# A change to a kernel

A Trainium2 kernel in raw Bass. Each change is traced through the code before it is run; then its result is given, and at the end why.

## The inputs

From the reference program:

~~~python
kernel_name = 'mk_xattn_ffn_d1_seqx_r8_f9c058'
~~~

The reference program's inputs, by name, type and shape:

~~~text
x: float32 [16, 56, 128]
ctx_1024: float32 [16, 1500, 128]
mask_BxSxS2_bf1: bool [16, 56, 1500]
L0_xattn_Wq: float32 [16, 128, 64]
L0_xattn_Wk: float32 [16, 128, 64]
L0_xattn_Wv: float32 [16, 128, 64]
L0_xattn_Wo: float32 [1024, 128]
L0_ffn_ln1_w: float32 [128]
L0_ffn_ln2_w: float32 [128]
L0_ffn_wq: float32 [128, 128]
L0_ffn_wk: float32 [128, 64]
L0_ffn_wv: float32 [128, 64]
L0_ffn_wo: float32 [128, 128]
L0_ffn_router_w: float32 [128, 8]
L0_ffn_w_gate: float32 [8, 128, 448]
L0_ffn_w_up: float32 [8, 128, 448]
L0_ffn_w_down: float32 [8, 448, 128]
~~~

## The kernel

This version passes the check below. Parts that the changes do not touch are left out, as marked.

~~~python
from contextlib import ExitStack
import concourse.bass as bass
from concourse import mybir
ALU = mybir.AluOpType
ACT = mybir.ActivationFunctionType
AX_X = mybir.AxisListType.X
F32 = mybir.dt.float32
F32R = mybir.dt.float32r
BF16 = mybir.dt.bfloat16
I32 = mybir.dt.int32
U8 = mybir.dt.uint8
B, SQ, D = 16, 56, 128
SK = 1500
H, DH = 16, 64
KT = 125
NT = SK // KT
HALF = H // 2 * SQ
COLS = H * SQ
HP = H // 2
KV = 8
SMALL = 12
HA, DA, E, M = 16, 8, 8, 448
DUOS, WIDE = E // 2, 2 * M
# ... lines 24 to 31 stand in the diff
AW = 2 * (2 * DA + 2)
EARLY = 4
SPLIT_AT = (3, 6, 9)
RMS_EPS = 1e-6
SCALE_A = float(1.0 / DA ** 0.5)
PAIRS = B // 2
ROW2 = 64
ROWS = ROW2 + SQ
CH = 500
NCH = SK // CH
# ... lines 42 to 45 left out
HEADS_FOLD = 4
TILES, TR = 7, 128
MAIN, REST = 2 * SQ, 8
TILES_OF = (4, 3)
CHUNKS = TILES * NCH
UNITS = 2 * NT
SLOTS = 11
NP = 4
# ... lines 54 to 63 left out
TURN_BANKS = (0, 5)
def xattn_ffn_kernel(nc: bass.Bass, t, out):
    ctx, cross, attention, folding = ExitStack(), ExitStack(), ExitStack(), ExitStack()
    with ctx:
        def kept(name, shape, dtype=F32):
            return ctx.enter_context(nc.sbuf_tensor(name, shape, dtype))
        def sb(name, shape, dtype=F32):
            return cross.enter_context(nc.sbuf_tensor(name, shape, dtype))
        def early(name, shape, dtype=F32):
            return folding.enter_context(nc.sbuf_tensor(name, shape, dtype))
        def own(name, shape, dtype=F32):
            return attention.enter_context(nc.sbuf_tensor(name, shape, dtype))
        def sem(name):
            return ctx.enter_context(nc.semaphore(name))
        x_rows = kept("x_rows", [128, PAIRS, D])
        ident = kept("ident", [128, 128])
        stats = kept("stats", [128, PAIRS, 6])
        moments = kept("moments", [128, PAIRS, 2])
        nrm = kept("nrm", [128, 4, PAIRS])
        attn_w = {n: kept(f"attn_{n}", [D, D]) for n in ("q", "q_turned", "k", "k_turned", "v", "o")}
        router = kept("router", [D, E])
        ln_w = kept("ln_w", [D, 2])
        cos_t, sin_t = kept("cos_t", [D, ROW2]), kept("sin_t", [D, ROW2])
        head_sel = kept("head_sel", [D, HA])
        v_sel = kept("v_sel", [2 * SQ, D])
# ... lines 89 to 110 left out
        o_pair = sb("o_pair", [D, H, 128])
        w_q = early("w_q", [2 * DH, 2, HEADS_FOLD, D])
        w_k = early("w_k", [2 * DH, 2, HEADS_FOLD, D])
        xn = early("xn", [128, PAIRS, D])
        folding.close()
        p_rows |= {s: sb(f"p_rows{s}", [TR, SK]) for s in (7, 8, 9, 10)}
        cross.close()
        z = kept("z", [128, PAIRS, D])
        zn = kept("zn", [128, PAIRS, D])
        hT = kept("hT", [D, PAIRS * 128])
# ... lines 121 to 127 stand in the diff
        causal_f = own("causal_f", [SQ, COLS])
        causal = own("causal", [SQ, COLS], BF16)
        ident_b = own("ident_b", [SQ, ROWS], BF16)
        v_heads = own("v_heads", [2 * SQ, B, HA // 2, 2 * DA + 2])
        k_heads = [own(f"k_heads{i}", [D, HA, SQ]) for i in range(4)]
        att_max = own("att_max", [128, PAIRS, HA])
        att_inv = own("att_inv", [128, PAIRS, HA])
        ao = [own(f"ao{i}", [128, D]) for i in range(2)]
        aoT = [own(f"aoT{i}", [D, ROWS]) for i in range(2)]
        att = [own(f"att{i}", [128, HA, SQ]) for i in range(3)]
        attT = [own(f"attT{i}", [2 * SQ, HA // 2, ROWS]) for i in range(2)]
        attention.close()
        h_hi, h_lo = kept("h_hi", [D, PAIRS * 128], F32R), kept("h_lo", [D, PAIRS * 128], F32R)
        gates = kept("gates", [128, PAIRS, E])
        gate_max, gate_sum = kept("gate_max", [128, PAIRS]), kept("gate_sum", [128, PAIRS])
# ... lines 143 to 156 stand in the diff
        down_lo = [kept(f"down_lo{i}", [MT, NM, D], F32R) for i in range(2)]
        def bank(name):
            return ctx.enter_context(nc.psum_tensor(name, [128, 512], F32))
        scores = [bank(f"scores{i}") for i in range(2)]
        outT = [bank(f"outT{i}") for i in range(2)]
        pT = [bank(f"pT{i}") for i in range(2)]
        misc = [bank(f"misc{i}") for i in range(2)]
        bank = scores + outT + pT + misc
        s_x = sem("s_x")
        s_wqk, s_wvo, s_const = sem("s_wqk"), sem("s_wvo"), sem("s_const")
# ... lines 167 to 190 left out
        s_zn, s_hT, s_hT_sb = sem("s_zn"), sem("s_hT"), sem("s_hT_sb")
        s_qk, s_rope, s_v, s_v_sb = sem("s_qk"), sem("s_rope"), sem("s_v"), sem("s_v_sb")
        s_kh, s_att, s_att_sub, s_att_exp = sem("s_kh"), sem("s_att"), sem("s_att_sub"), sem("s_att_exp")
        s_attT, s_attT_sb, s_ao, s_ao_sb = sem("s_attT"), sem("s_attT_sb"), sem("s_ao"), sem("s_ao_sb")
        s_aoT, s_aoT_sb, s_wo, s_z = sem("s_aoT"), sem("s_aoT_sb"), sem("s_wo"), sem("s_z")
        s_zn2, s_h2, s_h_hi, s_h_lo = sem("s_zn2"), sem("s_h2"), sem("s_h_hi"), sem("s_h_lo")
        s_h2_sb = sem("s_h2_sb")
        s_logits, s_lmax, s_lexp, s_gates = sem("s_logits"), sem("s_lmax"), sem("s_lexp"), sem("s_gates")
        s_gT, s_gT_hi, s_gT_lo = sem("s_gT"), sem("s_gT_hi"), sem("s_gT_lo")
        s_up_raw, s_down_raw, s_sel = sem("s_up_raw"), sem("s_down_raw"), sem("s_sel")
# ... lines 201 to 214 stand in the diff
        def query_parts(tile, pair, k, two):
            g, folded = FOLD_ORDER[k], misc[k % 2][:, 0:HEADS_FOLD * ROWS].rearrange("p (h n) -> p h n", n=ROWS)
            rows = folded[:, :, ROW2 * two:ROW2 * two + SQ]
            whole = HEADS_FOLD if g < 3 else 2
            parts = [(tile[:, 2 * g:2 * g + whole // 2, 0:MAIN].rearrange("p t (h n) -> p t h n", h=2),
                      rows[:, 0:whole, :].rearrange("p (t h) n -> p t h n", h=2))]
            if g == 3:
                parts.append((tile[:, :, MAIN:TR].rearrange("p t (h n) -> p h t n", h=2),
                              rows[:, 2:4, :].rearrange("p h (t n) -> p h t n", n=REST)))
            return parts
        @block.sync
        def _(sp):
            sp.wait_ge(s_set, 1)
            for half in range(2):
                sp.dma_start(x_rows[ROW2 * half:ROW2 * half + SQ, :, :],
                             t["x"].rearrange("(t two) q d -> two q t d", two=2)[half]).then_inc(s_x, 16)
# ... lines 231 to 252 left out
            for k, name in enumerate(("wvT", "wo")):
# ... lines 254 to 271 left out
            for c, name in ((causal_f, "causal"), (rank_tri, "rank_tri"), (expert_sel_f, "expert_sel")):
                sp.dma_start(c[:], t[name]).then_inc(s_mixed, 16)
            for e in range(DUOS):
# ... lines 275 to 278 left out
            for c in range(2):
                sp.wait_ge(s_final, c + 1)
                for half in range(2):
                    sp.dma_start(out.rearrange("(t two) q d -> two q t d", two=2)[half][:, 4 * c:4 * c + 4],
                                 z[ROW2 * half:ROW2 * half + SQ, 4 * c:4 * c + 4, :]).then_inc(s_out, 16)
            sp.wait_ge(s_out, 64)
        @block.tensor
        def _(pe):
            banks = scores + outT
            def fold_weights(which, g):
                part, rows = g in (1, 2), slice(DH * (g >= 2), DH * (g >= 2) + DH)
                w1, w2 = (w_vo[:, 0], w_vo[:, 1]) if which else (w_q, w_k)
                if which:
# ... lines 292 to 296 left out
                o = misc[g % 2] if which else banks[g]
                for k in range(HEADS_FOLD):
                    mm = nc.tensor.matmul(o[:, k * D:(k + 1) * D], w1[rows, part, k, :], w2[rows, part, k, :],
                                          start=True, stop=True)
                mm.then_inc(s_fold, 1)
            def fold_queries(pair, k):
# ... lines 303 to 305 left out
                elif pair >= 2:
                    pe.wait_ge(s_y_add, pair - 1)
                for i in range(HEADS_FOLD):
                    mm = nc.tensor.matmul(misc[k % 2][:, i * ROWS:(i + 1) * ROWS], a_w[:, HEADS_FOLD * g + i, :],
                                          xnT[:, pair, 0:ROWS], start=True, stop=True)
                mm.then_inc(s_q, 1)
            def score(b, d):
                i, c, n = d // NCH, d % NCH, CHUNKS * b + d
                q, ks = b % 2, slice(c * CH, c * CH + CH)
# ... lines 315 to 324 left out
            def turn(b, u):
                half, j, n = u // NT, u % NT, UNITS * b + u
                if j == 0:
                    pe.wait_ge(s_p, TILES * b + (TILES_OF[0], TILES)[half])
                if n >= 2:
                    pe.wait_ge(s_p_lo, n - 1)
                for i in range(TILES_OF[half]):
                    slot = (TILES * b + TILES_OF[0] * half + i) % SLOTS
                    mm = nc.tensor.transpose(pT[n % 2][0:KT, i * TR:(i + 1) * TR], p_rows[slot][:, j * KT:(j + 1) * KT],
                                             ident[:])
                mm.then_inc(s_pT, 1)
            def weigh(n):
                b, u = n // UNITS, n % UNITS
                half, j, q, w = u // NT, u % NT, b % 2, n % NP
                vs, cols = slice(j * D, (j + 1) * D), TILES_OF[half] * TR
                o = outT[half][:, 0:cols]
                if u == 0:
                    pe.wait_ge(s_v_lo, 2 * (b + 1))
                if j == 0 and b:
                    pe.wait_ge(s_o, 2 * b - 1 + half)
# ... lines 345 to 348 left out
            def project(pair, k):
# ... lines 350 to 352 left out
                for h in range(HEADS_OUT * k, HEADS_OUT * (k + 1)):
                    mm = nc.tensor.matmul(misc[0][0:ROWS, 0:D], o_pair[:, h, 0:ROWS], b_w[:, h, :],
                                          start=(h == 0), stop=(h == H - 1))
                if k == len(PROJECT_AT) - 1:
                    mm.then_inc(s_y, 1)
            def step(b):
                last = b == B - 1
                for u in range(UNITS):
                    turn(b, u)
                    if u < CHUNKS and not last:
# ... lines 363 to 365 left out
                    if b == 0 and u in WEIGHTS_FOLD_AT:
                        fold_weights(1, WEIGHTS_FOLD_AT.index(u))
                    if b % 2 == 0 and b and u in PROJECT_AT:
                        project(b // 2 - 1, PROJECT_AT.index(u))
# ... lines 370 to 373 left out
                    if u == TURN_ROWS_AT and last:
                        turn_rows(0, s_zn, s_hT)
                    if u in QK_AT and last:
                        query_key(0, QK_AT.index(u))
            def turn_rows(c, done, sem_, at=None):
                for i in range(4 * c, 4 * c + 4):
                    pe.wait_ge(done, i + 1)
                    mm = nc.tensor.transpose(bank[TURN_BANKS[c] if at is None else at][:, i % 4 * 128:i % 4 * 128 + 128],
                                             zn[:, i, :], ident[:])
                mm.then_inc(sem_, 1)
            def query_key(c, k):
# ... lines 385 to 389 left out
                nc.tensor.matmul(bank[QK_BANKS[c][k]][:], attn_w[("k", "k_turned", "q", "q_turned")[k]][:],
# ... lines 391 to 394 left out
            for i in range(PAIRS):
                pe.wait_ge(s_xn, i + 1)
                mm = nc.tensor.transpose(pT[i // 4][:, (i % 4) * D:(i % 4) * D + D], xn[:, i, :], ident[:])
                if i % 4 == 3:
                    mm.then_inc(s_xT, 1)
# ... lines 400 to 409 left out
            def batch(tile, b):
                return tile[:, ROW2 * b:ROW2 * b + SQ]
            def values(c):
# ... lines 413 to 415 left out
                for b in range(8 * c, 8 * c + 8):
                    mm = nc.tensor.matmul(bank[6 + b // 4 % 2][0:2 * SQ, b % 4 * D:b % 4 * D + D],
                                          hT_twice[:, b, :], attn_w["v"][:], start=True, stop=True)
                    if b % 4 == 3:
                        mm.then_inc(s_v, 1)
            def attend(i):
# ... lines 422 to 426 left out
                for c in range(2):
                    nc.tensor.matmul(bank[2 * (i % 2) + c][0:ROWS, 0:HALF], ident_b[:],
                                     causal[:, c * HALF:(c + 1) * HALF], start=True, stop=False)
                for h in range(2):
                    b = 2 * i + h
                    pe.wait_ge(s_kh, b + 1)
                    for c in range(2):
                        mm = nc.tensor.matmul(bank[2 * (i % 2) + c][ROW2 * h:ROW2 * h + SQ, 0:HALF], batch(qT, b),
                                              k_heads[b % 4][:, HP * c:HP * (c + 1), :], start=False, stop=True)
                mm.then_inc(s_att, 1)
            def turn_attention(i):
# ... lines 438 to 440 left out
                for hp in range(HA // 2):
                    mm = nc.tensor.transpose(bank[4 + hp // 4][0:2 * SQ, hp % 4 * ROWS:hp % 4 * ROWS + ROWS],
                                             att[i % 3][0:ROWS, 2 * hp:2 * hp + 2, :], ident[0:ROWS, 0:ROWS])
                mm.then_inc(s_attT, 1)
            def weigh_values(i):
# ... lines 446 to 450 left out
                for hp in range(HA // 2):
                    mm = nc.tensor.matmul(bank[out_banks(i)[0]][0:ROWS, AW * hp:AW * (hp + 1)], attT[i % 2][:, hp, :],
                                          v_heads[:, 2 * i:2 * i + 2, hp, :], start=True, stop=True)
                mm.then_inc(s_ao, 1)
            def turn_output(i):
# ... lines 456 to 458 left out
                nc.tensor.transpose(bank[out_banks(i)[1]][:, 0:ROWS], ao[i % 2][0:ROWS, :], ident[0:ROWS, 0:ROWS]) \
                    .then_inc(s_aoT, 1)
            def project_output(i):
                pe.wait_ge(s_aoT_sb, i + 1)
                nc.tensor.matmul(bank[out_banks(i)[2]][0:ROWS, 128:256], aoT[i % 2][:], attn_w["o"][:],
# ... lines 464 to 469 left out
            for i in range(PAIRS + 1):
# ... lines 471 to 478 left out
                elif 1 < i < PAIRS:
# ... lines 480 to 491 left out
            for i in (PAIRS - 2, PAIRS - 1):
                project_output(i)
            for c in range(2):
                turn_rows(c, s_zn2, s_h2, 4 + c)
            for i in range(PAIRS):
                pe.wait_ge(s_h2_sb, i // 4 + 1)
                mm = nc.tensor.matmul(bank[6][0:ROWS, E * i:E * i + E], hT[:, 128 * i:128 * i + ROWS], router[:],
                                      start=True, stop=True)
            mm.then_inc(s_logits, 1)
# ... lines 501 to 514 stand in the diff
                if n % (2 * NM) == 0:
# ... lines 516 to 524 stand in the diff
                    nc.tensor.matmul(o, up_hi[e % 2][:, k, ms], columns(h_hi, half), start=True, stop=False)
                    nc.tensor.matmul(o, up_hi[e % 2][:, k, ms], columns(h_lo, half), start=False, stop=False)
                    nc.tensor.matmul(o, up_lo[e % 2][:, k, ms], columns(h_hi, half), start=False, stop=True) \
                        .then_inc(sem_, 1)
            def down(n):
# ... lines 530 to 544 stand in the diff
                mm.then_inc(s_moe, 1)
            hidden(0)
            hidden(1)
            pe.wait_ge(s_gates, 1)
            for i in range(PAIRS):
                mm = nc.tensor.transpose(bank[4 + i // 4][0:E, i % 4 * 128:i % 4 * 128 + ROWS], gates[0:ROWS, i, :],
                                         ident[0:ROWS, 0:ROWS])
                if i % 4 == 3:
                    mm.then_inc(s_gT, 1)
            hidden(2)
            spread_gates(0)
            hidden(3)
            for n in range(EARLY, STEPS + LAG_E):
                if EARLY <= n < STEPS:
                    hidden(n)
                if n >= LAG_E:
                    down(n - LAG_E)
                if n == STEPS + LAG_E - 2:
# ... lines 563 to 565 left out
        def _(act):
            banks = scores + outT
            def take_weights(which, g):
                act.wait_ge(s_fold, len(banks) + g + 1 if which else FOLD_ORDER.index(g) + 1)
                rows = slice(HEADS_FOLD * g, HEADS_FOLD * (g + 1))
                if which:
                    nc.scalar.copy(b_w[:, rows, :], misc[g % 2][:]).then_inc(s_folded, 1)
                else:
                    nc.scalar.activation(a_w[:, rows, :], banks[g][:], ACT.Copy, scale=-SCALE).then_inc(s_folded, 1)
            def split_keys(b, c):
                if c == 0:
                    act.wait_ge(s_raw_kT, 16 * (b + 1))
                ks = slice(c * KH, (c + 1) * KH)
                nc.scalar.copy(kT_hi[b % 2][:, ks], raw_kT[:, ks]).then_inc(s_kT_hi, 1)
            def split_values(b, c):
                if c == 0:
                    act.wait_ge(s_raw_v, 16 * (b + 1))
                vs = slice(c * VH, (c + 1) * VH)
                nc.scalar.copy(v_hi[b % 2][:, vs], raw_v[:, vs]).then_inc(s_v_hi, 1)
            def take_queries(pair, k):
                act.wait_ge(s_q, 4 * pair + k + 1)
                for two in range(2):
                    for part, (o, folded) in enumerate(query_parts(q_hi[two], pair, k, two)):
                        ins = nc.scalar.copy(o, folded)
# ... lines 590 to 596 left out
            def high_part(n):
# ... lines 598 to 601 left out
                nc.scalar.copy(p_hi[n % NP][:, 0:cols], pT[n % 2][0:KT, 0:cols]).then_inc(s_p_hi, 1)
            def take_output(b, half):
                act.wait_ge(s_pv, UNITS * b + NT * (half + 1))
                if b == 0 and half == 0:
                    act.wait_ge(s_o_set, 1)
                if b % 2 == 0 and b and half == 0:
                    act.wait_ge(s_y, b // 2)
                first, count, at = TILES_OF[0] * half, TILES_OF[half], ROW2 * (b % 2)
                rows = outT[half][:, 0:count * TR].rearrange("p (t n) -> p t n", n=TR)
                nc.scalar.copy(o_pair[:, 2 * first:2 * (first + count), at:at + SQ].rearrange("p (t h) n -> p t h n", h=2),
                               rows[:, :, 0:MAIN].rearrange("p t (h n) -> p t h n", h=2))
                nc.scalar.copy(o_pair[:, H - 2:H, at + REST * first:at + REST * (first + count)]
                               .rearrange("p h (t n) -> p t h n", n=REST),
                               rows[:, :, MAIN:TR].rearrange("p t (h n) -> p t h n", h=2)).then_inc(s_o, 1)
            def step(b):
                last = b == B - 1
                for u in range(UNITS):
# ... lines 619 to 621 left out
                    if b == 0 and u in WEIGHTS_FOLD_AT:
                        take_weights(1, WEIGHTS_FOLD_AT.index(u))
                    if u == NT + LAG:
                        take_output(b, 0)
                    if last:
# ... lines 627 to 637 left out
            for part, loaded in enumerate((s_wqk, s_wqk2)):
# ... lines 639 to 657 left out
            def twice(c):
                act.wait_ge(s_hT_sb, c + 1)
                for k in range(2):
                    nc.scalar.copy(hT_twice[:, 8 * c:8 * c + 8, SQ * k:SQ * k + SQ],
                                   hT[:, 512 * c:512 * c + 512].rearrange("p (b n) -> p b n", n=ROW2)[:, :, 0:SQ]) \
# ... lines 663 to 665 left out
            nc.scalar.copy(v_heads[:, :, :, 2 * DA:], v_sel[:].rearrange("p (h two d) -> p h two d", two=2, d=DA)[:, :, :, 0]
                           .unsqueeze(1).to_broadcast([2 * SQ, B, HA // 2, 2])).then_inc(s_v_ones, 1)
            act.wait_ge(s_mixed, 48)
            nc.scalar.copy(causal[:], causal_f[:]).then_inc(s_cast, 1)
            nc.scalar.copy(ident_b[:, 0:ROW2], ident[0:SQ, 0:ROW2]).then_inc(s_cast, 1)
            nc.scalar.copy(ident_b[:, ROW2:], ident[0:SQ, 0:SQ]).then_inc(s_cast, 1)
# ... lines 672 to 674 left out
            def take_attT(i):
# ... lines 676 to 678 left out
                for c in range(2):
                    nc.scalar.copy(attT[i % 2][:, 4 * c:4 * c + 4, :],
                                   bank[4 + c][0:2 * SQ, 0:4 * ROWS].rearrange("p (h n) -> p h n", h=4)) \
                        .then_inc(s_attT_sb, 1)
            def take_aoT(i):
# ... lines 684 to 686 left out
                nc.scalar.copy(aoT[i % 2][:], bank[out_banks(i)[1]][:, 0:ROWS]).then_inc(s_aoT_sb, 1)
            def split_expert(e, k):
                act.wait_ge((s_up_raw, s_up_raw, s_down_raw)[k], 16 * (e + 1))
                if e >= 2:
                    act.wait_ge(s_down if k == 2 else s_up, 2 * NM * (e - 1))
                if k < 2:
                    nc.scalar.copy(up_hi[e % 2][:, k, :], up_raw[:, k, :]).then_inc(s_w_hi, 1)
                else:
                    nc.scalar.copy(down_hi[e % 2][:], down_raw[:]).then_inc(s_w_hi, 1)
            for i in range(PAIRS + 3):
                if i == 1:
                    twice(1)
                if 3 <= i:
                    take_aoT(i - 3)
                if i < PAIRS:
                    exponentials_a(i)
                if 1 <= i <= PAIRS:
                    take_attT(i - 1)
                if i in WEIGHTS_AT:
# ... lines 706 to 729 stand in the diff
                nc.scalar.copy(h_hi[:, 512 * c:512 * c + 512], hT[:, 512 * c:512 * c + 512]).then_inc(s_h_hi, 1)
            act.wait_ge(s_lmax, 1)
            nc.scalar.activation(gates[0:ROWS], gates[0:ROWS], ACT.Exp).then_inc(s_lexp, 1)
            silu_of(0)
            silu_of(1)
            act.wait_ge(s_gT_set, 1)
            for c in range(2):
                act.wait_ge(s_gT, c + 1)
                nc.scalar.copy(gateT[0:E, 512 * c:512 * c + 512].rearrange("p (b n) -> p b n", n=128)[:, :, 0:ROWS],
                               bank[4 + c][0:E, :].rearrange("p (b n) -> p b n", n=128)[:, :, 0:ROWS]).then_inc(s_gT_hi, 1)
            silu_of(2)
            silu_of(3)
# ... lines 742 to 756 stand in the diff
            chained = [0]
            def then(ins, *more):
                for x in (ins, *more):
                    chained[0] += 1
                    x.then_inc(s_step, 1)
                dve.wait_ge(s_step, chained[0])
            def rsqrt_seed(v, y, a):
                vi, yi, ai = (w.bitcast(I32) for w in (v, y, a))
                then(nc.vector.tensor_scalar(ai, vi, 1, None, ALU.logical_shift_right))
                then(nc.vector.tensor_scalar(yi, ai, -1, RSQRT_SEED, ALU.mult, ALU.add))
            def newton(v, y, a):
                then(nc.vector.scalar_tensor_tensor(out=a, in0=y, scalar=-0.5, in1=y, op0=ALU.mult, op1=ALU.mult))
                then(nc.vector.tensor_tensor(a, a, v, ALU.mult))
                then(nc.vector.scalar_tensor_tensor(out=y, in0=a, scalar=1.5, in1=y, op0=ALU.add, op1=ALU.mult))
# ... lines 771 to 774 left out
            def variances(first, end):
                then(*[nc.vector.bn_aggr(moments[:, i, :], stats[:, i, :]) for i in range(first, end)])
                then(nc.vector.tensor_scalar(nrm[:, 0, first:end], moments[:, first:end, 1], LN_EPS, None, ALU.add))
# ... lines 778 to 781 left out
            for i in range(PAIRS):
                nc.vector.tensor_scalar(xn[:, i, :], x_rows[:, i, :], moments[:, i, 0:1], nrm[:, 1, i:i + 1],
                                        ALU.subtract, ALU.mult).then_inc(s_xn, 1)
            for half in range(2):
                dve.wait_ge(s_xT, half + 1)
                nc.vector.tensor_copy(xnT[:, 4 * half:4 * half + 4, :], pT[half][:]).then_inc(s_xT_used, 1)
            def split_first_keys(b, c):
                dve.wait_ge(s_kT_hi, 2 * b + c + 1)
                ks = slice(c * KH, (c + 1) * KH)
# ... lines 791 to 801 left out
            def mask_scores(b, d):
# ... lines 803 to 812 left out
                nc.vector.tensor_tensor_reduce(out=p_rows[n % SLOTS][:, c * CH:(c + 1) * CH], in0=scores[g % 2][0:TR, 0:CH],
                                               in1=bias_rows[n % MASKS][:, c * CH:(c + 1) * CH], scale=1.0, scalar=BIG / 2,
                                               op0=ALU.add, op1=ALU.min, accum_out=min_part[:, n, c:c + 1]) \
# ... lines 816 to 829 left out
            def add_output(pair):
                dve.wait_ge(s_y, pair + 1)
                rows = x_rows[0:ROWS, pair, :]
                nc.vector.tensor_tensor(rows, misc[0][0:ROWS, 0:D], rows, ALU.add).then_inc(s_y_add, 1)
            mean_sq, inv_rms = nrm[:, 2, :], nrm[:, 3, :]
            def layernorm(first, end):
                then(*[nc.vector.tensor_scalar(z[:, i, :], x_rows[:, i, :], moments[:, i, 0:1], nrm[:, 1, i:i + 1],
                                               ALU.subtract, ALU.mult) for i in range(first, end)])
            def squares(first, end):
                for i in range(first, end):
                    nc.vector.tensor_tensor_reduce(out=zn[:, i, :], in0=z[:, i, :], in1=z[:, i, :], scale=1.0,
                                                   scalar=0.0, op0=ALU.mult, op1=ALU.add,
                                                   accum_out=nrm[:, 2, i:i + 1]).then_inc(s_square, 1)
            def mean_squares(first, end):
                then(nc.vector.tensor_scalar(mean_sq[:, first:end], mean_sq[:, first:end], 1.0 / D, RMS_EPS,
                                             ALU.mult, ALU.add))
            def rmsnorm(first, end, sem_):
                for i in range(first, end):
                    nc.vector.tensor_scalar(zn[:, i, :], z[:, i, :], nrm[:, 3, i:i + 1], None, ALU.mult).then_inc(sem_, 1)
            def take_turned(which, c, done, sem_, at=None):
                dve.wait_ge(done, c + 1)
                nc.vector.tensor_scalar(hT[:, 512 * c:512 * c + 512], bank[TURN_BANKS[c] if at is None else at][:], ln_w[:, which:which + 1], None,
                                        ALU.mult).then_inc(sem_, 1)
            def rotate(c, k):
                dst, at = (kT, qT)[k], 6 * c + 3 * k
                dve.wait_ge(s_qk, 4 * c + 2 * k + 2)
                for j, (o, table) in enumerate(((turn_a, cos_t), (turn_b, sin_t))):
                    if at:
                        dve.wait_ge(s_rope, at)
                    nc.vector.tensor_tensor(o[:].rearrange("p (b n) -> p b n", n=ROW2),
                                            bank[QK_BANKS[c][2 * k + j]][:].rearrange("p (b n) -> p b n", n=ROW2),
                                            table[:].unsqueeze(1).to_broadcast([D, 8, ROW2]), ALU.mult) \
                        .then_inc(s_rope, 1)
                dve.wait_ge(s_rope, at + 2)
                nc.vector.tensor_tensor(dst[:, 512 * c:512 * c + 512], turn_a[:], turn_b[:], ALU.add).then_inc(s_rope, 1)
            def norms_step(u):
# ... lines 866 to 893 left out
                if u in (QK_AT[2], QK_AT[3] + 1):
                    rotate(0, (QK_AT[2], QK_AT[3] + 1).index(u))
            def step(b):
                last = b == B - 1
                for u in range(UNITS):
                    low_part(UNITS * b + u)
                    if u < CHUNKS and not last:
# ... lines 901 to 903 left out
                    if last:
# ... lines 905 to 927 left out
            def place_values(c):
                for g in (2 * c, 2 * c + 1):
                    dve.wait_ge(s_v, g + 1)
                    nc.vector.tensor_tensor(
                        v_heads[:, 4 * g:4 * g + 4, :, 0:2 * DA],
                        bank[6 + g % 2][0:2 * SQ, :].rearrange("p (b h n) -> p b h n", b=4, n=2 * DA),
                        v_sel[:].rearrange("p (h n) -> p h n", n=2 * DA).unsqueeze(1)
                        .to_broadcast([2 * SQ, 4, HA // 2, 2 * DA]), ALU.mult) \
# ... lines 936 to 951 left out
            def subtract_max(i):
                dve.wait_ge(s_att, i + 1)
                s_ = [bank[2 * (i % 2) + c][0:ROWS, 0:HALF].rearrange("p (h n) -> p h n", h=HP) for c in range(2)]
# ... lines 955 to 963 left out
            def take_ao(i):
# ... lines 965 to 967 left out
                own = [bank[out_banks(i)[0]][ROW2 * h:ROW2 * h + SQ, 0:AW * HA // 2]
                       .rearrange("p (h b n) -> p h b n", b=2, n=2 * DA + 2)[:, :, h, :] for h in range(2)]
                inv_ = [att_inv[ROW2 * h:ROW2 * h + SQ, i, :].rearrange("p (h two) -> p h two", two=2) for h in range(2)]
                then(*[nc.vector.reciprocal(inv_[h], own[h][:, :, 2 * DA:]) for h in range(2)])
                for h in range(2):
                    ins = nc.vector.tensor_tensor(
                        ao[i % 2][ROW2 * h:ROW2 * h + SQ, :].rearrange("p (h two d) -> p h two d", two=2, d=DA),
                        own[h][:, :, 0:2 * DA].rearrange("p h (two d) -> p h two d", d=DA),
                        inv_[h].unsqueeze(3).to_broadcast([SQ, HA // 2, 2, DA]), ALU.mult)
                ins.then_inc(s_ao_sb, 1)
            def add_attention(i):
                dve.wait_ge(s_wo, i + 1)
                nc.vector.tensor_tensor(z[0:ROWS, i, :], bank[out_banks(i)[2]][0:ROWS, 128:256], z[0:ROWS, i, :], ALU.add) \
# ... lines 981 to 1000 left out
            def split_expert(e, k):
# ... lines 1002 to 1005 left out
                else:
                    nc.vector.tensor_tensor(down_lo[e % 2][:], down_raw[:], down_hi[e % 2][:],
                                            ALU.subtract).then_inc(s_w_lo, 1)
            dve.wait_ge(s_logits, 1)
            logits = bank[6][0:ROWS, 0:PAIRS * E].rearrange("p (t e) -> p t e", e=E)
            R = [ROWS, PAIRS, E]
# ... lines 1012 to 1016 left out
            R4 = [ROWS, PAIRS, E, E]
# ... lines 1018 to 1021 left out
            then(nc.vector.tensor_tensor(same[0:ROWS], same[0:ROWS],
                                         rank_tri[0:ROWS].unsqueeze(1).to_broadcast(R4), ALU.mult))
            then(nc.vector.tensor_tensor(above[0:ROWS], above[0:ROWS], same[0:ROWS], ALU.add))
            then(nc.vector.tensor_reduce(rank[0:ROWS], above[0:ROWS], AX_X, ALU.add))
            then(nc.vector.scalar_tensor_tensor(out=rank[0:ROWS], in0=rank[0:ROWS], scalar=1.5, in1=gates[0:ROWS],
                                                op0=ALU.is_lt, op1=ALU.mult))
            then(nc.vector.tensor_reduce(gate_sum[0:ROWS], rank[0:ROWS], AX_X, ALU.add))
            then(nc.vector.reciprocal(gate_sum[0:ROWS], gate_sum[0:ROWS]))
            nc.vector.tensor_tensor(gates[0:ROWS], rank[0:ROWS], gate_sum[0:ROWS].unsqueeze(2).to_broadcast(R),
                                    ALU.mult).then_inc(s_gates, 1)
            def activate(n):
# ... lines 1033 to 1041 stand in the diff
                dve.wait_ge(s_gT_hi, c + 1)
                cols = slice(512 * c, 512 * c + 512)
                pick = lambda w: w.rearrange("p (b n) -> p b n", n=128)[:, :, 0:ROWS]
                nc.vector.tensor_tensor(pick(gateT[LOW:LOW + E, cols]), pick(bank[4 + c][0:E, :]), pick(gateT[0:E, cols]),
                                        ALU.subtract).then_inc(s_gT_lo, 1)
            activate(2)
            activate(3)
# ... lines 1049 to 1064 stand in the diff
                rows = z[0:ROWS, 4 * c:4 * c + 4, :]
                nc.vector.tensor_tensor(rows, bank[7 - c][0:ROWS, :].rearrange("p (t n) -> p t n", n=D), rows, ALU.add) \
                    .then_inc(s_final, 1)
        @block.gpsimd
        def _(pool):
            def split_values(b, c):
                pool.wait_ge(s_v_hi, 2 * b + c + 1)
                vs = slice(c * VH, (c + 1) * VH)
                nc.gpsimd.tensor_tensor(v_lo[b % 2][:, vs], raw_v[:, vs], v_hi[b % 2][:, vs], ALU.subtract) \
                    .then_inc(s_v_lo, 1)
            def split_keys(b, c):
                pool.wait_ge(s_kT_hi, 2 * b + c + 1)
                ks = slice(c * KH, (c + 1) * KH)
                nc.gpsimd.tensor_tensor(kT_lo[b % 2][:, ks], raw_kT[:, ks], kT_hi[b % 2][:, ks], ALU.subtract) \
                    .then_inc(s_kT_lo, 1)
            def mask_bias(n):
# ... lines 1081 to 1083 left out
                nc.gpsimd.tensor_scalar(bias_rows[n % MASKS][:], raw_mask[n % RAW_MASKS][:], -BIG, BIG, ALU.mult, ALU.add) \
                    .then_inc(s_bias, 1)
            def normalise(n):
                pool.wait_ge(s_inv, n + 1)
                p = p_rows[n % SLOTS]
                nc.gpsimd.tensor_scalar(p[:], p[:], inv[:, n:n + 1], 1.0, ALU.mult, ALU.mult).then_inc(s_p, 1)
            def step(b):
                for u in range(UNITS):
# ... lines 1092 to 1098 left out
                    if b == 0 and u == WEIGHTS_FOLD_AT[-1] + 2:
                        pool.wait_ge(s_folded, 2 * len(scores + outT))
                        nc.gpsimd.memset(o_pair[:, :, SQ:ROW2], 0.0).then_inc(s_o_set, 1)
# ... lines 1102 to 1110 left out
            for i in range(TILES):
# ... lines 1112 to 1115 left out
                elif i == TILES - 3:
# ... lines 1117 to 1120 left out
            for b in range(B):
# ... lines 1122 to 1125 left out
                nc.gpsimd.tensor_tensor(k_heads[b % 4][:],
                                        kT[:, ROW2 * b:ROW2 * b + SQ].unsqueeze(1).to_broadcast([D, HA, SQ]),
                                        head_sel[:].unsqueeze(2).to_broadcast([D, HA, SQ]), ALU.mult).then_inc(s_kh, 1)
            for k in range(3):
                pool.wait_ge(s_w_hi, k + 1)
                low, raw, high = ((up_lo[0][:, k, :], up_raw[:, k, :], up_hi[0][:, k, :]) if k < 2 else
                                  (down_lo[0][:], down_raw[:], down_hi[0][:]))
                nc.gpsimd.tensor_tensor(low, raw, high, ALU.subtract).then_inc(s_w_lo_first, 1)
            pool.wait_ge(s_zn2, PAIRS)
            nc.gpsimd.memset(gateT[:].bitcast(F32), 0.0).then_inc(s_gT_set, 1)
# ... lines 1136 to 1139 left out
            nc.gpsimd.memset(moeT[:], 0.0).then_inc(s_moe_set, 1)
            for n in range(STEPS):
                pool.wait_ge(s_act_hi, n + 1)
                if n >= NA:
                    pool.wait_ge(s_down, n - NA + 1)
                nc.gpsimd.tensor_tensor(act_lo[n % NA][:], act_f[n % NA][:], act_hi[n % NA][:], ALU.subtract) \
                    .then_inc(s_act_lo, 1)
def _constants():
    import numpy as np
    place = np.arange(ROW2, dtype=np.float32)[:, None]
    freq = (np.float32(1.0) / np.float32(10000.0) ** (np.arange(0, DA, 2, dtype=np.float32) / np.float32(DA)))
    angle = (place * freq[None, :].astype(np.float32)).astype(np.float32)
    cos = np.tile(np.cos(angle), (1, 2 * HA)).T
    sin = np.tile(np.concatenate([-np.sin(angle), np.sin(angle)], axis=1), (1, HA)).T
# ... lines 1154 to 1162 stand in the diff
            "head_sel": np.repeat(np.eye(HA, dtype=np.float32), DA, axis=0), "expert_sel": high_and_low,
            "rank_tri": np.broadcast_to(np.tril(np.ones((E, E), np.float32), -1), (128, E, E)).copy(),
            "ident": np.eye(128, dtype=np.float32)}
def kernel(x, ctx_1024, mask_BxSxS2_bf1, L0_xattn_Wq, L0_xattn_Wk, L0_xattn_Wv, L0_xattn_Wo, L0_ffn_ln1_w,
           L0_ffn_ln2_w, L0_ffn_wq, L0_ffn_wk, L0_ffn_wv, L0_ffn_wo, L0_ffn_router_w, L0_ffn_w_gate, L0_ffn_w_up,
           L0_ffn_w_down):
    import numpy as np
    import concourse.bacc as bacc
    from concourse.bass_utils import run_bass_kernel_spmd
    c = np.ascontiguousarray
    ctx = np.asarray(ctx_1024)
    wk = np.asarray(L0_ffn_wk)
    rows = np.concatenate([np.tile(np.arange(SQ), (TILES, 2)),
                           np.tile(np.arange(SQ).reshape(TILES, REST), (1, 2))], axis=1)
    def by_groups(w):
        w = w.reshape(DH, H // HEADS_FOLD, HEADS_FOLD, D)
        return c(np.concatenate([w[:, [0, 1]], w[:, [3, 2]]], axis=0))
    turned = np.arange(D) // DA * DA + (np.arange(D) + DA // 2) % DA
    arrays = {
# ... lines 1182 to 1184 left out
        "mask": c(c(mask_BxSxS2_bf1).view(np.uint8)[:, rows]).reshape(B * TILES, TR, SK),
        "wqT": by_groups(np.asarray(L0_xattn_Wq).transpose(2, 0, 1)),
        "wkT": by_groups(np.asarray(L0_xattn_Wk).transpose(2, 0, 1)),
        "wvT": by_groups(np.asarray(L0_xattn_Wv).transpose(2, 0, 1)),
        "wo": by_groups(np.asarray(L0_xattn_Wo).reshape(H, DH, D).transpose(1, 0, 2)),
        "attn_q": c(L0_ffn_wq),
        "attn_q_turned": c(np.asarray(L0_ffn_wq)[:, turned]),
        "attn_k": c(np.repeat(wk.reshape(D, KV, DA), HA // KV, axis=1).reshape(D, D)),
        "attn_k_turned": c(np.repeat(wk.reshape(D, KV, DA), HA // KV, axis=1).reshape(D, D)[:, turned]),
        "attn_v": c(np.repeat(np.asarray(L0_ffn_wv).reshape(D, KV, DA), HA // KV, axis=1).reshape(D, D)),
        "attn_o": c(L0_ffn_wo),
        "router": c(L0_ffn_router_w),
        "ln_w": c(np.stack([np.asarray(L0_ffn_ln1_w), np.asarray(L0_ffn_ln2_w)], axis=1)),
        "w_up": c(np.stack([np.asarray(w).reshape(DUOS, 2, D, M).transpose(0, 2, 1, 3).reshape(DUOS, D, WIDE)
                            for w in (L0_ffn_w_gate, L0_ffn_w_up)], axis=2)),
        "w_down": c(np.asarray(L0_ffn_w_down).reshape(DUOS, NM, MT, D).transpose(0, 2, 1, 3)),
# ... lines 1201 to 1203 left out
    t = {n: nc.dram_tensor(f"in_{n}", a.shape, mybir.dt.from_np(a.dtype), kind="ExternalInput").ap()
# ... lines 1205 to 1209 left out
~~~

## The check

Each version is built for the chip and then run in the instruction-level simulator with its race detector on. The run must end, and the outputs must be finite and agree with the reference within bounds. A version can fail by a data race, a semaphore race, a deadlock, NaN or inf, wrong values, a read of memory that it has not written, or a refusal by the build. The simulator fills memory that was never written with NaN and refuses most reads of bytes that still belong to an earlier tile.

## Change 1, to the kernel above

~~~diff
--- before.py
+++ after.py
@@ -24,8 +24,9 @@
 MT = 128
 NM = WIDE // MT
 STEPS = DUOS * 2 * NM
-SPREAD_AT = (0, M // MT, M // MT + 1)
-SPREADS = len(SPREAD_AT)
+MIDDLE, MH = M // MT, M % MT
+SPREAD_AT = (1, MIDDLE + 1)
+GATES = 8
 LOW = 32
 WEIGHTS_AT = (4, 5, 6)
 NA, LAG_E = 5, 4
@@ -121,7 +122,7 @@
         rank_tri = kept("rank_tri", [128, E, E])
         up_raw = kept("up_raw", [D, 2, WIDE])
         down_raw = kept("down_raw", [MT, NM, D])
-        expert_sel_f = kept("expert_sel_f", [128, DUOS, SPREADS, MT])
+        expert_sel_f = kept("expert_sel_f", [128, E, MT])
         hT_twice = own("hT_twice", [D, B, 2 * SQ])
         turn_a, turn_b = own("turn_a", [D, 512]), own("turn_b", [D, 512])
         qT, kT = own("qT", [D, PAIRS * 128]), own("kT", [D, PAIRS * 128])
@@ -143,14 +144,14 @@
         above, same = kept("above", [128, PAIRS, E, E]), kept("same", [128, PAIRS, E, E])
         rank = kept("rank", [128, PAIRS, E])
         gateT = kept("gateT", [128, PAIRS * 128], F32R)
-        gate_cols = [kept(f"gate_cols{i}", [MT, HALF]) for i in range(2)]
+        gate_cols = [kept(f"gate_cols{i}", [MT, HALF]) for i in range(GATES)]
         silu = [kept(f"silu{i}", [MT, HALF]) for i in range(NA)]
-        act_raw = [kept(f"act_raw{i}", [MT, HALF]) for i in range(NA)]
+        gated = kept("gated", [D, HALF])
         act_f = [kept(f"act_f{i}", [MT, HALF]) for i in range(NA)]
         act_hi = [kept(f"act_hi{i}", [MT, HALF], F32R) for i in range(NA)]
         act_lo = [kept(f"act_lo{i}", [MT, HALF], F32R) for i in range(NA)]
         moeT = kept("moeT", [D, PAIRS * 128])
-        expert_sel = kept("expert_sel", [128, DUOS, SPREADS, MT], F32R)
+        expert_sel = kept("expert_sel", [128, E, MT], F32R)
         up_hi = [kept(f"up_hi{i}", [D, 2, WIDE], F32R) for i in range(2)]
         up_lo = [kept(f"up_lo{i}", [D, 2, WIDE], F32R) for i in range(2)]
         down_hi = [kept(f"down_hi{i}", [MT, NM, D], F32R) for i in range(2)]
@@ -201,14 +202,13 @@
         s_w_hi, s_w_lo, s_w_lo_first = sem("s_w_hi"), sem("s_w_lo"), sem("s_w_lo_first")
         s_gc, s_gc_sb = sem("s_gc"), sem("s_gc_sb")
         s_gate, s_up, s_silu = sem("s_gate"), sem("s_up"), sem("s_silu")
-        s_act_raw, s_actf = sem("s_act_raw"), sem("s_actf")
+        s_actf = sem("s_actf")
+        s_gated, s_sum = sem("s_gated"), sem("s_sum")
         s_act_hi, s_act_lo, s_down = sem("s_act_hi"), sem("s_act_lo"), sem("s_down")
         s_moe_set, s_gT_set = sem("s_moe_set"), sem("s_gT_set")
         s_moeT, s_moe, s_res, s_final = sem("s_moeT"), sem("s_moe"), sem("s_res"), sem("s_final")
         def out_banks(i):
             return (6, 7, 7) if i < PAIRS - 1 else (0, 2, 3)
-        def spread_of(n):
-            return n // NM * SPREADS + sum(n % NM >= m for m in SPREAD_AT) - 1
         def low_parts(e, k):
             return (s_w_lo_first, k) if e == 0 else (s_w_lo, 3 * (e - 1) + k)
         block = ctx.enter_context(nc.Block())
@@ -501,14 +501,13 @@
             def columns(tile, half):
                 return tile[:, half * 512:half * 512 + 512].rearrange("p (b n) -> p b n", n=ROW2)[:, :, 0:SQ]
             def spread_gates(w):
-                e, half = w // (2 * SPREADS), w // SPREADS % 2
+                half, x = w // 2 % 2, w // 4 * 2 + w % 2
                 pe.wait_ge(s_gT_lo, 2)
                 pe.wait_ge(s_sel, 1)
                 if w >= 2:
                     pe.wait_ge(s_gc_sb, w - 1)
-                o = bank[6 + w % 2][0:MT, 0:HALF]
-                nc.tensor.matmul(o, expert_sel[:, e, w % SPREADS, :], columns(gateT, half), start=True, stop=True) \
-                    .then_inc(s_gc, 1)
+                nc.tensor.matmul(bank[6 + w % 2][0:MT, 0:HALF], expert_sel[:, x, :], columns(gateT, half),
+                                 start=True, stop=True).then_inc(s_gc, 1)
             def hidden(n):
                 e, half, m = n // (2 * NM), n // NM % 2, n % NM
                 ms = slice(MT * m, MT * m + MT)
@@ -516,9 +515,9 @@
                     pe.wait_ge(*low_parts(e, 2))
                 if n in (0, NM):
                     pe.wait_ge(s_h_lo, half + 1)
-                if m in SPREAD_AT and n:
-                    spread_gates(spread_of(n))
-                for k, (sem_, used) in enumerate(((s_gate, s_silu), (s_up, s_act_raw))):
+                if m in SPREAD_AT and n > SPREAD_AT[0]:
+                    spread_gates(n // NM * 2 + SPREAD_AT.index(m))
+                for k, (sem_, used) in enumerate(((s_gate, s_silu), (s_up, s_actf))):
                     if n >= 2:
                         pe.wait_ge(used, n - 1)
                     o = bank[2 * k + n % 2][0:MT, 0:HALF]
@@ -530,15 +529,24 @@
                 e, half, m = n // (2 * NM), n // NM % 2, n % NM
                 pe.wait_ge(*low_parts(e, 3))
                 pe.wait_ge(s_act_lo, n + 1)
-                o = bank[4 + half][:, 0:HALF]
-                first, last = e == 0 and m == 0, e == DUOS - 1 and m == NM - 1
-                nc.tensor.matmul(o, down_hi[e % 2][:, m, :], act_hi[n % NA][:], start=first, stop=False)
-                nc.tensor.matmul(o, down_hi[e % 2][:, m, :], act_lo[n % NA][:], start=False, stop=False)
-                nc.tensor.matmul(o, down_lo[e % 2][:, m, :], act_hi[n % NA][:], start=False, stop=last) \
-                    .then_inc(s_down, 1)
+                parts = []
+                if m <= MIDDLE:
+                    parts.append((0, slice(0, MT if m < MIDDLE else MH)))
+                if m >= MIDDLE:
+                    parts.append((1, slice(MH if m == MIDDLE else 0, MT)))
+                for which, rows in parts:
+                    w = n // NM * 2 + which
+                    first, last = m == (0, MIDDLE)[which], m == (MIDDLE, NM - 1)[which]
+                    if first and w >= 2:
+                        pe.wait_ge(s_gated, w - 1)
+                    o = bank[4 + which][:, 0:HALF]
+                    nc.tensor.matmul(o, down_hi[e % 2][rows, m, :], act_hi[n % NA][rows, :], start=first, stop=False)
+                    nc.tensor.matmul(o, down_hi[e % 2][rows, m, :], act_lo[n % NA][rows, :], start=False, stop=False)
+                    mm = nc.tensor.matmul(o, down_lo[e % 2][rows, m, :], act_hi[n % NA][rows, :], start=False, stop=last)
+                mm.then_inc(s_down, 1)
             def turn_back(c):
                 pe.wait_ge(s_moeT, c + 1)
-                pe.wait_ge(s_gc_sb, DUOS * 2 * SPREADS)
+                pe.wait_ge(s_gc_sb, 2 * E)
                 for k in range(4):
                     mm = nc.tensor.transpose(bank[7 - c][0:ROWS, D * k:D * (k + 1)],
                                              moeT[:, 128 * (4 * c + k):128 * (4 * c + k) + ROWS], ident[:])
@@ -706,24 +714,19 @@
                     split_expert(0, WEIGHTS_AT.index(i))
             def take_gates(w):
                 act.wait_ge(s_gc, w + 1)
-                if w >= 2:
-                    act.wait_ge(s_actf, NM * ((w - 1) // SPREADS) + SPREAD_AT[(w - 1) % SPREADS])
-                nc.scalar.copy(gate_cols[w % 2][:], bank[6 + w % 2][0:MT, 0:HALF]).then_inc(s_gc_sb, 1)
+                if w >= GATES:
+                    act.wait_ge(s_gated, w - GATES + 1)
+                nc.scalar.copy(gate_cols[w % GATES][:], bank[6 + w % 2][0:MT, 0:HALF]).then_inc(s_gc_sb, 1)
             def silu_of(n):
                 act.wait_ge(s_gate, n + 1)
                 if n >= NA:
-                    act.wait_ge(s_act_raw, n - NA + 1)
+                    act.wait_ge(s_actf, n - NA + 1)
                 nc.scalar.activation(silu[n % NA][:], bank[n % 2][0:MT, 0:HALF], ACT.Silu).then_inc(s_silu, 1)
             def high(n):
                 act.wait_ge(s_actf, n + 1)
                 if n >= NA:
                     act.wait_ge(s_down, n - NA + 1)
                 nc.scalar.copy(act_hi[n % NA][:], act_f[n % NA][:]).then_inc(s_act_hi, 1)
-            def take_sum(c):
-                act.wait_ge(s_moe_set, 1)
-                act.wait_ge(s_down, STEPS - (1 - c) * NM)
-                nc.scalar.copy(moeT[:, 512 * c:512 * c + 512].rearrange("p (b n) -> p b n", n=ROW2)[:, :, 0:SQ],
-                               bank[4 + c][:, 0:HALF].rearrange("p (b n) -> p b n", n=SQ)).then_inc(s_moeT, 1)
             nc.scalar.copy(expert_sel[:], expert_sel_f[:]).then_inc(s_sel, 1)
             for c in range(2):
                 act.wait_ge(s_h2_sb, c + 1)
@@ -742,15 +745,13 @@
             for n in range(STEPS + 1):
                 if n < STEPS:
                     if n % NM in SPREAD_AT:
-                        take_gates(spread_of(n))
+                        take_gates(n // NM * 2 + SPREAD_AT.index(n % NM))
                     if n >= EARLY:
                         silu_of(n)
                 if n >= 1:
                     high(n - 1)
                 if n % (2 * NM) in SPLIT_AT and n // (2 * NM) < DUOS - 1:
                     split_expert(n // (2 * NM) + 1, SPLIT_AT.index(n % (2 * NM)))
-            for c in range(2):
-                take_sum(c)
         @block.vector
         def _(dve):
             nc.vector.memset(x_rows[:], 0.0).then_inc(s_set, 1)
@@ -1033,9 +1034,29 @@
                 dve.wait_ge(s_up, n + 1)
                 dve.wait_ge(s_silu, n + 1)
                 if n >= NA:
-                    dve.wait_ge(s_actf, n - NA + 1)
-                nc.vector.tensor_tensor(act_raw[n % NA][:], bank[2 + n % 2][0:MT, 0:HALF], silu[n % NA][:], ALU.mult) \
-                    .then_inc(s_act_raw, 1)
+                    dve.wait_ge(s_act_lo, n - NA + 1)
+                nc.vector.tensor_tensor(act_f[n % NA][:], bank[2 + n % 2][0:MT, 0:HALF], silu[n % NA][:], ALU.mult) \
+                    .then_inc(s_actf, 1)
+            def gate_expert(w):
+                half, n = w // 2 % 2, w // 2 * NM + (MIDDLE, NM - 1)[w % 2]
+                total = moeT[:, 512 * half:512 * half + 512].rearrange("p (b n) -> p b n", n=ROW2)[:, :, 0:SQ]
+                own = bank[4 + w % 2][:, 0:HALF].rearrange("p (b n) -> p b n", n=SQ)
+                gate = gate_cols[w % GATES][:].rearrange("p (b n) -> p b n", n=SQ)
+                dve.wait_ge(s_down, n + 1)
+                dve.wait_ge(s_gc_sb, w + 1)
+                if w in (0, 2):
+                    dve.wait_ge(s_moe_set, 1)
+                    nc.vector.tensor_tensor(total, own, gate, ALU.mult).then_inc(s_gated, 1)
+                else:
+                    if w == 2 * E - 2:
+                        dve.wait_ge(s_moeT, 1)
+                    elif w >= 3:
+                        dve.wait_ge(s_sum, w - (3 if w == 2 * E - 1 else 2))
+                    nc.vector.tensor_tensor(gated[:].rearrange("p (b n) -> p b n", n=SQ), own, gate, ALU.mult).then_inc(s_gated, 1)
+                dve.wait_ge(s_gated, w + 1)
+                if w not in (0, 2):
+                    nc.vector.tensor_tensor(total, total, gated[:].rearrange("p (b n) -> p b n", n=SQ), ALU.add) \
+                        .then_inc(s_moeT if w // 4 == DUOS - 1 and w % 2 else s_sum, 1)
             activate(0)
             activate(1)
             for c in range(2):
@@ -1049,16 +1070,16 @@
             for n in range(STEPS):
                 if n >= EARLY:
                     activate(n)
-                dve.wait_ge(s_act_raw, n + 1)
-                dve.wait_ge(s_gc_sb, spread_of(n) + 1)
-                if n >= NA:
-                    dve.wait_ge(s_act_lo, n - NA + 1)
-                nc.vector.tensor_tensor(act_f[n % NA][:], act_raw[n % NA][:], gate_cols[spread_of(n) % 2][:], ALU.mult) \
-                    .then_inc(s_actf, 1)
+                d = n - LAG_E - 1
+                if d >= 0 and d % NM in (MIDDLE, NM - 1):
+                    gate_expert(d // NM * 2 + (d % NM > MIDDLE))
                 if n % (2 * NM) in SPLIT_AT and n // (2 * NM) < DUOS - 1:
                     split_expert(n // (2 * NM) + 1, SPLIT_AT.index(n % (2 * NM)))
                 if n == 2 * NM:
                     nc.vector.tensor_tensor(z[0:ROWS], z[0:ROWS], x_rows[0:ROWS], ALU.add).then_inc(s_res, 1)
+            for d in range(STEPS - LAG_E - 1, STEPS):
+                if d % NM in (MIDDLE, NM - 1):
+                    gate_expert(d // NM * 2 + (d % NM > MIDDLE))
             dve.wait_ge(s_res, 1)
             for c in range(2):
                 dve.wait_ge(s_moe, c + 1)
@@ -1154,9 +1175,8 @@
     causal = np.where(np.arange(SQ)[None, :] > np.arange(SQ)[:, None], np.float32(-BIG), np.float32(0.0))
     v_sel = np.zeros((2, SQ, HA // 2, 2, DA), np.float32)
     v_sel[0, :, :, 0], v_sel[1, :, :, 1] = 1.0, 1.0
-    whose = np.arange(DUOS)[:, None, None] * 2 + (np.array(SPREAD_AT)[:, None] * MT + np.arange(MT)) // M
-    expert_sel = (np.arange(E)[:, None, None, None] == whose).astype(np.float32)
-    high_and_low = np.zeros((128,) + expert_sel.shape[1:], np.float32)
+    expert_sel = np.broadcast_to(np.eye(E, dtype=np.float32)[:, :, None], (E, E, MT))
+    high_and_low = np.zeros((128, E, MT), np.float32)
     high_and_low[0:E] = high_and_low[LOW:LOW + E] = expert_sel
     return {"cos": cos.astype(np.float32), "sin": sin.astype(np.float32),
             "causal": np.tile(causal, (1, HA)).astype(np.float32), "v_sel": v_sel.reshape(2 * SQ, D),
~~~

### Trace

**1. The diff, hunk by hunk.**
- Constants: SPREADS goes; MIDDLE = 448 // 128 = 3, MH = 64, SPREAD_AT = (1, 4), GATES = 8. NM = 7 and STEPS = 56 stay.
- Buffers: expert_sel_f and expert_sel become [128, 8, 128]; gate_cols grows from 2 to 8; act_raw goes; gated comes.
- Semaphores: s_act_raw goes; s_gated and s_sum come; spread_of goes.
- PE: spread_gates reindexed; hidden waits on s_actf; down splits step m = 3 by rows and uses bank 4 + which instead of bank 4 + half; turn_back waits for s_gc_sb 16.
- ACT: take_gates and silu_of get new waits; take_sum goes.
- DVE: activate writes act_f directly; gate_expert multiplies PSUM by the gate and sums into moeT; a tail loop follows.
- Host: the expert_sel constant.

**2. Spread numbering.** Does every w from 0 to 15 occur once, in order? `if m in SPREAD_AT and n > SPREAD_AT[0]` skips n = 1, and the explicit `spread_gates(0)` supplies w = 0. n = 4 gives w = 1, n = 8 gives 2, n = 11 gives 3, n = 53 gives 15. ACT's take_gates occurs at n = 1, 4, 8, 11, ..., 53 with the same numbers. Total 16 = 2 * E, as turn_back expects. The expert is w // 4 * 2 + w % 2: w = 2 gives expert 0, half 1; w = 5 gives expert 3, half 0. That matches down's w = n // 7 * 2 + which.

**3. The gate columns.** expert_sel[:, x, :] is 128 x 128, with ones in rows x and 32 + x; gateT carries high and low parts there and zeros elsewhere from the memset. Each of the 128 output rows therefore holds expert x's gate, which suits a product with [D, HALF]. The host shape (128, E, MT) matches the DMA tile.

**4. Reuse of banks 6 and 7, and of gate_cols.** PE at w waits s_gc_sb w - 1, so copy w - 2 has read the bank. ACT at w = 8 waits s_gated 1, so gate_expert(0) has read slot 0; w = 15 waits 8, the last reader of slot 7. Both counts are exact.

**5. down and its operands.** For m = 0..2 all 128 rows go to bank 4. At m = 3 rows 0:64 end bank 4's group and rows 64:128 start bank 5's; m = 4..6 go to bank 5. Stationary and moving slices both start at partition 0 or 64, so row positions agree. Could the row tiles collide? The two halves write different banks; the Trainium skill's PSUM page warns of different row tiles in one bank. In bank 4 the 0:64 tile follows a full-array matmul, and in bank 5 a full-array one follows 64:128; those pairs share rows, so they are not disjoint tiles running side by side. Each bank has one open group whose first matmul has start=True, so no bits are cleared under another group.

**6. Banks 4 and 5 against DVE.** gate_expert(0) waits s_down 4, after both parts of m = 3. The next start in bank 4 is n = 7, w = 2, with `pe.wait_ge(s_gated, w - 1)` = 1. Bank 5's next is n = 10, w = 3, needing 2, which is gate_expert(1). s_gated rises once per w in order, so this is exact. The earlier gate transposes in these banks were read by ACT and DVE before s_gT_lo 2, which spread_gates(0) awaited.

**7. The activation ring.** hidden(n) waits s_actf n - 1, so activate(n - 2) has read bank 2 + n % 2. silu_of(5) waits s_actf 1: activate(0) has read silu[0]. activate(5) waits s_act_lo 1: Pool has read act_f[0], and ACT read it earlier because Pool waits on s_act_hi. act_hi still waits on s_down, incremented once per n by `mm.then_inc(s_down, 1)` on the last matmul; the Trainium skill says matmuls complete in program order. No hole there.

**8. Sums in moeT.** w = 0 and w = 2 write a half directly after s_moe_set 1. w = 1 fills gated, waits s_gated 2 and adds: s_sum 1. w = 3 waits 1 and makes 2; w = 4 waits 2 and makes 3; generally w makes w - 1. w = 12 makes 11; w = 13 waits 11 and makes s_moeT 1; w = 14 waits s_moeT 1 and makes s_sum 12; w = 15 waits 15 - 3 = 12 and makes s_moeT 2. Thus gated is never overwritten before its reader finishes, and total is never read before its last write. DVE pipelining does not break it: each dependency has a wait. Views are all [128, 8, 56]; in the products one operand is PSUM, one SBUF.

**9. Can the engines stall?** PE runs hidden(n), down(n - 4). DVE at n = 8 does activate(8), then gate_expert(0), needing down(3), issued at PE's n = 7 before hidden(8). At n = 11, gate_expert(1) needs down(6), issued at n = 10. PE's down(10) at n = 14 needs s_gated 2, delivered after activate(11), hence after hidden(11). ACT's take_gates(2) at n = 8 needs hidden(8)'s spread, behind down(3), whose high(3) is at ACT's n = 4. activate(n) needs high(n - 5), at ACT's n - 4. No cycle appears.

**10. The end.** The main DVE loop reaches d = 50; the tail covers 51..55, giving d = 52 (w = 14) and d = 55 (w = 15). w = 13 is d = 48, at n = 53. The call at n = 58 in PE's loop is left out; if it is turn_back(0), s_moeT 1 depends on nothing later than step 53. moeT's padding columns stay zero from the memset, so the transposes read defined bytes.

**11. Placement.** After attention.close the net growth before up_hi is 10752 - 8960 + 1792 - 2048 = 1536 bytes. Attention's buffers sum to about 70064 bytes; up_hi, written while attention runs, moves from offset 75584 to 77120, still beyond them. gate_cols, silu, gated and act_* are first written after the gates or hidden(0), which follow all attention. moeT now covers 68928 to 73024, over part of attT, and its memset stands behind `pool.wait_ge(s_zn2, PAIRS)`. Total space falls by 512.

**12. A shift of 2048 bytes.** expert_sel_f shrinks by 2048, so hT_twice, turn_a, qT, kT and causal_f sit lower over the cross-attention buffers, and rotate writes some in the last batch. Which cross buffers lie there is left out, as are the waits before the DMAs. It remains an unseen risk, with no printed fault.

**13. Weighing.** No printed line shows a fault. The riskiest new access is DVE's read of bank 4 or 5 beside PE's next group, closed by `pe.wait_ge(s_gated, w - 1)` and `dve.wait_ge(s_down, n + 1)`. The forecast is a pass, with the shifted overlay as the main doubt.

Verdict before the run: it passes the check (chance of passing: 80 in 100).

### Result

The version passed the check. It also gave the right result on a Trainium2 chip.

## Why change 1 passed

A near version failed with a data race:

~~~text
RaceCondition: Single-core race (core 0)
WRITE(up_hi0) without proper synchronization with prior op WRITE(attT1) which is Activation instruction #738, but this WRITE is only synchronized with Activation instructions through #735.
Prior Instruction I-8462 : ACT TensorCopy wait:S[s_ao]>=2 out=[dt.float32@attT1_set:[[960, 112], [1, 480]]] in=[dt.float32@pT0_set:[[512, 112], [1, 480]]]  update:S[s_attT_sb]++1
Current Instruction I-8465 : ACT TensorCopy wait:S[s_up_raw]>=16 out=[dt.float32r@up_hi0_set:[[1792, 128], [1, 896]]] in=[dt.float32@up_raw_set:[[1792, 128], [1, 896]]]  update:S[s_w_hi]++1
  Fi
~~~

From that version to this one:

~~~diff
--- before.py
+++ after.py
@@ -27,4 +27,5 @@
 MIDDLE, MH = M // MT, M % MT
 SPREAD_AT = (1, MIDDLE + 1)
+GATES = 8
 LOW = 32
 WEIGHTS_AT = (4, 5, 6)
@@ -144,5 +145,5 @@
         rank = kept("rank", [128, PAIRS, E])
         gateT = kept("gateT", [128, PAIRS * 128], F32R)
-        gate_cols = [kept(f"gate_cols{i}", [MT, HALF]) for i in range(2)]
+        gate_cols = [kept(f"gate_cols{i}", [MT, HALF]) for i in range(GATES)]
         silu = [kept(f"silu{i}", [MT, HALF]) for i in range(NA)]
         gated = kept("gated", [D, HALF])
@@ -714,7 +715,7 @@
             def take_gates(w):
                 act.wait_ge(s_gc, w + 1)
-                if w >= 2:
-                    act.wait_ge(s_gated, w - 1)
-                nc.scalar.copy(gate_cols[w % 2][:], bank[6 + w % 2][0:MT, 0:HALF]).then_inc(s_gc_sb, 1)
+                if w >= GATES:
+                    act.wait_ge(s_gated, w - GATES + 1)
+                nc.scalar.copy(gate_cols[w % GATES][:], bank[6 + w % 2][0:MT, 0:HALF]).then_inc(s_gc_sb, 1)
             def silu_of(n):
                 act.wait_ge(s_gate, n + 1)
@@ -1041,5 +1042,5 @@
                 total = moeT[:, 512 * half:512 * half + 512].rearrange("p (b n) -> p b n", n=ROW2)[:, :, 0:SQ]
                 own = bank[4 + w % 2][:, 0:HALF].rearrange("p (b n) -> p b n", n=SQ)
-                gate = gate_cols[w % 2][:].rearrange("p (b n) -> p b n", n=SQ)
+                gate = gate_cols[w % GATES][:].rearrange("p (b n) -> p b n", n=SQ)
                 dve.wait_ge(s_down, n + 1)
                 dve.wait_ge(s_gc_sb, w + 1)
~~~

The riskiest place is memory layout. ACT writes `up_hi[e % 2]` through `split_expert(0, ...)` inside the attention loop, so with no added wait up_hi0 must lie beyond every `own` buffer still in use there; the region of all of them is reused after `attention.close()`. By the printed shapes those buffers take about 70064 bytes, with attT1 last, at about 66224 to 70064. With `for i in range(GATES)` and `GATES = 8`, the kept buffers before up_hi0 take 77120 bytes, so it clears attT1.

The near version had two gate_cols, six fewer at 1792 bytes, that is 10752 bytes less. up_hi0 then began at 66368, inside attT1. The message names that pair: I-8462 writes attT1, and I-8465 writes up_hi0 waiting only on `S[s_up_raw]>=16`. Both are ACT copies, and the later one was synchronized only through Activation instruction #735, not #738.

The rule comes from the message: two overlapping writes on ACT need a synchronization, and issue order did not supply it. The changed waits and slot indices in the near diff follow from the extra buffers; they do not order this pair. In the starting kernel up_hi0 began at 75584, so there too layout kept the two apart.

The trace in hindsight. Step 11 decided the race risk: recounted, 70064, 75584, 77120, the growth of 1536 and the fall of 512 all hold. Step 13 ranked the bank 4 and 5 reads as riskiest, though the near version broke on the layout that step 11 had checked; the bank waits do hold. Step 11 did not place expert_sel, which lies at 73024 to 77120, also beyond attention. Step 12 left the 2048-byte shift of the attention buffers open, and step 10 guessed at the omitted call at n = 58; the clean simulator run settles both for the simulator, and the chip gave the right result.

To carry over. When a change adds, removes or resizes buffers ahead of one that is written early over a released region, recompute its byte offset against the last buffer still in use there, because its safety may rest on layout alone with no wait.
